# A change to a kernel

A Trainium2 kernel in raw Bass. Each change is traced through the code before it is run; then its result is given, and at the end why.

## The kernel

This version passes the check below. Parts that the changes do not touch are left out, as marked.

~~~python
import concourse.bass as bass
from concourse import mybir
from contextlib import ExitStack
def flamingo_block(nc, io):
    fp32, bf16, i32 = mybir.dt.float32, mybir.dt.bfloat16, mybir.dt.int32
    ALU = mybir.AluOpType
    ACT = mybir.ActivationFunctionType
    AX = mybir.AxisListType
    B, S, D = io["x"].shape
    KEYS = io["ctx_1024"].shape[1]
    F = io["L0_ffn_W_fc"].shape[0]
    RANK = io["L0_ffn_A_fc"].shape[0]
    P = 128
    NH, HD = 16, D // 16
    HG = 4
    G = NH // HG
    QT = S // P
    KT = -(-KEYS // P)
    TAIL = KEYS - (KT - 1) * P
    BANK = 512
    HALF = (KEYS + 1) // 2
    PARTS = 3
# ... lines 23 to 25 left out
    TR = TERMS * HD
    XR = 2 * PARTS
    KR = XR + TR
    FC = F // P
# ... lines 30 to 32 left out
    PLAIN_TOP = 1024.0
    EPS = 1e-5
    QMAX = 127.0
# ... lines 36 to 41 stand in the diff
    def settled(eng, sem_, value):
        eng.wait_ge(sem_, value)
        eng.sem_inc(passed, 1)
    def cuts(width):
        return [(a, min(a + BANK, width)) for a in range(0, width, BANK)]
    with ExitStack() as ctx:
        def sb(name, shape, dt):
            return ctx.enter_context(nc.sbuf_tensor(name, shape, dt))
        def sem(name):
            return ctx.enter_context(nc.semaphore(name))
        ps = ctx.enter_context(nc.psum_tensor("ps", [P, 8, BANK], fp32))
# ... lines 53 to 66 stand in the diff
        b_qk = sb("b_qk", [P, 3], fp32)
        bv_all = sb("bv_all", [P, D], fp32)
        w_o = sb("w_o", [P, G, D], fp32)
# ... lines 70 to 78 stand in the diff
        rng = sb("rng", [P, 4], fp32)
        stat_t = sb("stat_t", [PARTS, 1], fp32)
        stat_d = sb("stat_d", [PARTS, PARTS], fp32)
        allstat = sb("allstat", [P, PARTS], fp32)
        plain = sb("plain", [P, 1], fp32)
        general_i = sb("general_i", [1, 1], i32)
        half_neg = sb("half_neg", [P, B * QT], fp32)
# ... lines 86 to 90 left out
        mx_neg = sb("mx_neg", [P, 2, HG * QT], fp32)
        mx_res = sb("mx_res", [P, 2, HG * QT], fp32)
        mx_bf = sb("mx_bf", [P, 2, HG * QT, PARTS], bf16)
        w_fcT = sb("w_fcT", [P, F], fp32)
# ... lines 95 to 108 stand in the diff
        k_full = pt_flat[:, 0:2 * KEYS].rearrange("p (b k) -> p b k", b=2)
        qn = ot_flat[:, 0:TOK].rearrange("p (t d) -> p t d", d=D)
        qc = ot_flat[:, TOK:2 * TOK].rearrange("p (t d) -> p t d", d=D)
        qsq = ot_flat[:, 2 * TOK:3 * TOK].rearrange("p (t d) -> p t d", d=D)
# ... lines 113 to 118 left out
        mT_res = k_op[:, m_off + 2 * KT * S:m_off + 4 * KT * S].bitcast(fp32)
        mask0 = v_in[:, :, :].rearrange("p t d -> p (t d)")[:, 0:KEYS]
        m0_off = m_off + 4 * KT * S
# ... lines 122 to 127 stand in the diff
        wf_b = v_op[:, 3, 0:4, :, :].rearrange("p t h c -> p (t h c)")
        wf_r = v_in[:, 0:4, :].rearrange("p t d -> p (t d)")
        wp_r = v_in[:, 4:8, :].rearrange("p t d -> p (t d)")
        inv_s = sb("inv_s", [P, 4], fp32)
        a_fc = sb("a_fc", [RANK, D], fp32)
        bl_fc = sb("bl_fc", [P, FC, RANK], fp32)
        a_pj = v_op[0:RANK, 0, 4:8, :, :].rearrange("p t h c -> p (t h c)")
# ... lines 135 to 146 stand in the diff
        passed = sem("passed")
        x_loaded = sem("x_loaded")
        proj_loaded = sem("proj_loaded")
        mask_loaded = sem("mask_loaded")
        ffn_loaded = sem("ffn_loaded")
        wo_loaded = sem("wo_loaded")
        consts = sem("consts")
# ... lines 154 to 160 left out
        xnT_sb = sem("xnT_sb")
# ... lines 162 to 166 left out
        mT_ps = sem("mT_ps")
        mT_sb = sem("mT_sb")
        mT_split = sem("mT_split")
        m0_split = sem("m0_split")
        ext_in = sem("ext_in")
        ext_flag = sem("ext_flag")
        ext_out = sem("ext_out")
        stat_ready = sem("stat_ready")
        stat_ps = sem("stat_ps")
        stat_diag = sem("stat_diag")
        stat_bc = sem("stat_bc")
        flag_ready = sem("flag_ready")
        wq_ready = sem("wq_ready")
# ... lines 180 to 182 left out
        weff_sb = sem("weff_sb")
        v_op_set = sem("v_op_set")
        ctx_loaded = [sem(f"ctx_loaded{p}") for p in range(2)]
        kv_stored = [sem(f"kv_stored{p}") for p in range(2)]
        ctxT_ps = sem("ctxT_ps")
# ... lines 188 to 191 left out
        v_ev = sem("v_ev")
        k_split = sem("k_split")
        kq_loaded = [sem(f"kq_loaded{g}") for g in range(G)]
        v_loaded = sem("v_loaded")
        v_op_ready = sem("v_op_ready")
# ... lines 197 to 202 left out
        s2_ready = sem("s2_ready")
        exp_done = sem("exp_done")
        pv_done = sem("pv_done")
# ... lines 206 to 217 stand in the diff
        h_sb = sem("h_sb")
        out_ps = sem("out_ps")
        out_ready = sem("out_ready")
        out_stored = [sem(f"out_stored{p}") for p in range(2)]
        block = ctx.enter_context(nc.Block())
        TT = (KT + 3) // 4
        CH = cuts(KEYS)
# ... lines 225 to 227 left out
        def _(sp):
            sp.dma_start(x_sb[:, :, :], io["x"].rearrange("b (t p) d -> p (b t) d", p=P)).then_inc(x_loaded, 16)
# ... lines 230 to 233 left out
            sp.dma_start(bv_all[:, :], io["L0_xattn_bv"].rearrange("(a d) -> a d", a=1).to_broadcast([P, D])).then_inc(proj_loaded, 16)
            sp.dma_start(mask_q[:, :, :], io["mask_SxS2_fk0"].rearrange("(t p) k -> p t k", p=P)).then_inc(mask_loaded, 16)
            sp.dma_start(mask0[:, :], io["mask_SxS2_fk0"][0:1, :].to_broadcast([P, KEYS])).then_inc(mask_loaded, 16)
            sp.wait_ge(wq_ready, 1)
            for j in range(HG):
                sp.dma_start(w_o[32 * j:32 * j + HD, :, :],
                             io["L0_xattn_Wo"].rearrange("(g j d) n -> j d g n", g=G, j=HG)[j]).then_inc(wo_loaded, 16)
            sp.dma_start(w_o[HD:HD + 1, 0, :], io["L0_xattn_bo"].rearrange("(a d) -> a d", a=1)).then_inc(wo_loaded, 16)
            sp.wait_ge(m0_split, 1)
            for a in range(PARTS):
                sp.dma_start(ext[PARTS + a:PARTS + a + 1, :], m0_hi[0:1, a * KEYS:(a + 1) * KEYS]).then_inc(ext_in, 16)
# ... lines 245 to 249 left out
            def load_ctx(b, p):
                full = (KT - 1) * P
                sp.dma_start(ctx_in[:, p, 0:KT - 1, :],
                             io["ctx_1024"][b, 0:full, :].rearrange("(t p) d -> p t d", p=P)).then_inc(ctx_loaded[p], 16)
                sp.dma_start(ctx_in[0:TAIL, p, KT - 1, :], io["ctx_1024"][b, full:KEYS, :]).then_inc(ctx_loaded[p], 16)
            def store_kv(b, p):
                for a in range(PARTS):
# ... lines 257 to 280 stand in the diff
                    sp.dma_start(kv_k[XR + HD * r0:XR + HD * (r0 + np_), g, :, :],
                                 k_scr[b, h0:h0 + HG, 0:np_, :, :].rearrange("h a d k -> (a d) h k")).then_inc(kq_loaded[g], 16)
                src = q_scr[h0:h0 + HG, :, :, bass.ds(b * S, S)].rearrange("h t d s -> (t d) h s")
                sp.dma_start(q1_op[XR:KR, g, :, :], src).then_inc(kq_loaded[g], 16)
                sp.dma_start(q2_op[XR:KR, g, :].rearrange("r (h s) -> r h s", h=HG), src).then_inc(kq_loaded[g], 16)
# ... lines 286 to 306 stand in the diff
        @block.gpsimd
        def _(pool):
            n = [0]
            def link(ins):
                n[0] += 1
                ins.then_inc(pool_chain, 1)
                pool.wait_ge(pool_chain, n[0])
# ... lines 314 to 317 left out
            nc.gpsimd.tensor_copy(identb[:, :], ident[:, :]).then_inc(consts, 1)
            link(nc.gpsimd.memset(sel[:, :], 0.0))
            nc.gpsimd.affine_select(out=sel[:, :].rearrange("p (j r) -> p j r", j=HG), in_=sel[:, :].rearrange("p (j r) -> p j r", j=HG),
                                    compare_op=ALU.not_equal, fill=1.0, base=-HD,
                                    pattern=[[-32, HG], [0, 32]], channel_multiplier=1).then_inc(consts, 1)
            link(nc.gpsimd.memset(ones_m[:, :], 0.0))
# ... lines 324 to 330 stand in the diff
            nc.gpsimd.tensor_tensor(ln_rstd[:, :], ln_var[:, :], half_neg[:, :], ALU.pow).then_inc(rstd_ready, 1)
            for t0, t1 in ((0, KT - 1), (KT - 1, KT)):
                rows = P if t0 == 0 else TAIL
# ... lines 334 to 336 left out
                    pool.wait_ge(mT_sb, KT)
                link(nc.gpsimd.tensor_copy(maskT[0:rows, t0:t1, 0, :], full))
                link(nc.gpsimd.tensor_tensor(res, full, maskT[0:rows, t0:t1, 0, :], ALU.subtract))
# ... lines 340 to 346 stand in the diff
            def spread_v(b, g):
                src = v_in[:, :, HD * HG * g:HD * HG * (g + 1)].rearrange("p t (h d) -> p t h d", h=HG)
                nc.gpsimd.tensor_copy(v_op[:, g, 0:KT - 1, :, 0:HD], src[:, 0:KT - 1])
                nc.gpsimd.tensor_copy(v_op[0:TAIL, g, KT - 1, :, 0:HD], src[0:TAIL, KT - 1]).then_inc(v_op_ready, 1)
            def split_max(u, par):
                settled(pool, mx_ready, u + 1)
                nc.gpsimd.tensor_copy(mx_bf[:, par, :, 0], mx_neg[:, par, :]).then_inc(mx_split, 1)
                pool.wait_ge(mx_split, 4 * u + 1)
                nc.gpsimd.tensor_tensor(mx_res[:, par, :], mx_neg[:, par, :], mx_bf[:, par, :, 0], ALU.subtract).then_inc(mx_split, 1)
                settled(pool, mx_split, 4 * u + 2)
# ... lines 357 to 363 stand in the diff
                split_max(nxt, (g + 1) % 2)
                if g == G - 1:
# ... lines 366 to 371 left out
            with pool.Fori(0, B - 1) as i:
                for g in range(G):
# ... lines 374 to 387 stand in the diff
            act.dma_start(wp_in, io["L0_ffn_W_proj"]).then_inc(ffn_loaded, 16)
            act.dma_start(gates[:, 0:1], io["g_xattn"].rearrange("(a d) -> a d", a=1).to_broadcast([P, 1])).then_inc(ffn_loaded, 16)
            act.dma_start(gates[:, 1:2], io["g_ffn"].rearrange("(a d) -> a d", a=1).to_broadcast([P, 1])).then_inc(ffn_loaded, 16)
# ... lines 391 to 396 left out
            act.dma_start(b_pj[:, :], io["L0_ffn_b_proj"].rearrange("(a d) -> a d", a=1).to_broadcast([P, D])).then_inc(ffn_loaded, 16)
            act.wait_ge(ffn_loaded, 160)
            act.activation(tgates[:, :], gates[:, :], ACT.Tanh).then_inc(act_chain, 1)
# ... lines 400 to 402 left out
            nc.scalar.mul(blT_pj[:, :], bank(6)[0:RANK, 0:D], 2.0).then_inc(lora_sb, 1)
            for c in range(4):
                act.wait_ge(xnT_ps, c + 1)
                act.activation(xnT[:, c * BANK:(c + 1) * BANK], bank(c), ACT.Copy).then_inc(xnT_sb, 1)
# ... lines 407 to 414 left out
            for t in range(KT):
                r = key_rows(t)
                act.wait_ge(mT_ps, t + 1)
                act.activation(mT_full[0:r, t * S:(t + 1) * S], bank(4 + t % 2)[0:r, 0:S], ACT.Copy).then_inc(mT_sb, 1)
            act.wait_ge(weff_ps, 1)
            act.activation(w_fcT[:, :], bank(6), ACT.Copy).then_inc(weff_sb, 1)
            act.wait_ge(weff_ps, 2)
            act.activation(w_pjT[:, :, :].rearrange("p c d -> p (c d)"), bank(7), ACT.Copy).then_inc(weff_sb, 1)
# ... lines 423 to 425 left out
            with act.Fori(0, B // 2) as i:
                for p in range(2):
                    b = 2 * i + p
                    def take_ctx(c):
                        m = TT * b + c
                        lo, hi = CH[c]
                        act.wait_ge(v_ps, m + 1)
                        act.wait_ge(ctxT_ps, m + 1)
                        act.activation(ctxT[:, p, lo:hi], bank(c % 2)[:, 0:hi - lo], ACT.Copy).then_inc(ctxT_sb, 1)
                    def take_k(c):
                        m = TT * b + c
                        lo, hi = CH[c]
                        act.wait_ge(k_ps, m + 1)
                        act.activation(k_full[:, p, lo:hi], bank(2 + c % 2)[:, 0:hi - lo], ACT.Identity, bias=b_qk[:, 1:2])
                        act.activation(k_pool[:, p, 0, lo:hi], bank(2 + c % 2)[:, 0:hi - lo], ACT.Identity, bias=b_qk[:, 1:2]).then_inc(k_ev, 1)
                    act.wait_ge(k_split, b + 1)
                    act.wait_ge(kv_stored[p], 80 * (i + 1))
# ... lines 443 to 447 left out
            def take_max(u, g):
                act.wait_ge(mxT_ps, u + 1)
                act.activation(q2_op[0:PARTS, g, :], bank(6 + g % 2)[:, :].bitcast(bf16)[0:PARTS, :], ACT.Copy).then_inc(mxT_sb, 1)
            def unit(i, g, last):
                for t in range(KT):
                    step = KT * (G * i + g) + t
                    r = key_rows(t)
                    slot = (KT * g + t) % 4
                    for h in range(2):
# ... lines 457 to 459 left out
                        act.activation(pt[0:r, slot, h * BANK:(h + 1) * BANK], bank(4 + h)[0:r, :], ACT.Exp).then_inc(exp_done, 1)
# ... lines 461 to 463 left out
            with act.Fori(0, B - 1) as i:
                for g in range(G):
# ... lines 466 to 472 stand in the diff
                    act.wait_ge(xT2_ps, b + 1)
                    act.activation(x_nT[:, p, :], bank(3)[:, 0:S], ACT.Copy).then_inc(xT2_sb, 1)
                    for c in range(FC):
                        if c % 2 == 0:
                            act.wait_ge(h_ps, FC // 2 * b + c // 2 + 1)
# ... lines 478 to 480 left out
        def _(dve):
            n = [0]
            def link(ins):
                n[0] += 1
                ins.then_inc(dve_chain, 1)
# ... lines 486 to 492 stand in the diff
            dve.wait_ge(x_loaded, 16)
            link(nc.vector.reduce_sum(ln_sum[:, :], x_sb[:, :, :], AX.X))
            link(nc.vector.tensor_scalar(ln_mean[:, :], ln_sum[:, :], 1.0 / D, None, ALU.mult))
            link(nc.vector.tensor_tensor(qc[:, :, :], x_sb[:, :, :], bc(ln_mean[:, :]), ALU.subtract))
            link(nc.vector.tensor_tensor(qsq[:, :, :], qc[:, :, :], qc[:, :, :], ALU.mult))
            nc.vector.reduce_sum(ln_var[:, :], qsq[:, :, :], AX.X).then_inc(ln_ready, 1)
# ... lines 499 to 502 left out
            nc.vector.tensor_tensor(qn[:, :, :], qc[:, :, :], bc(ln_rstd[:, :]), ALU.mult).then_inc(xn_ready, 1)
# ... lines 504 to 506 left out
            nc.vector.tensor_tensor(m0_hi[0:1, 2 * KEYS:3 * KEYS], m0_res[0:1, :], m0_hi[0:1, KEYS:2 * KEYS], ALU.subtract).then_inc(m0_split, 1)
# ... lines 508 to 518 left out
            nc.vector.tensor_reduce(stat[:, 1:2], wp_in, AX.X, ALU.max, apply_absolute_value=True).then_inc(stat_ready, 1)
            dve.wait_ge(stat_ps, 1)
            link(nc.vector.reduce_max(stat_t[:, :], bank(5)[0:PARTS, 0:P], AX.X))
            nc.vector.tensor_scalar(stat_d[:, :], ident[0:PARTS, 0:PARTS], stat_t[:, 0:1], None, ALU.mult).then_inc(stat_diag, 1)
# ... lines 523 to 528 left out
            for k, (w, r_) in enumerate(((wf_in, wf_r), (wp_in, wp_r))):
# ... lines 530 to 533 left out
                nc.vector.tensor_tensor(r_, wf_b, w, ALU.add).then_inc(wq_ready, 1)
                dve.wait_ge(wq_ready, 2 + k)
            dve.wait_ge(q_ev, 4)
            nc.vector.tensor_tensor(q_res[:, :], q_full[:, :], q_bf[:, 0, :], ALU.subtract).then_inc(q_split, 1)
# ... lines 538 to 540 left out
            nc.vector.tensor_tensor(q_bf[:, 2, :], q_res[:, :], q_bf[:, 1, :], ALU.subtract).then_inc(q_split, 1)
            dve.wait_ge(ext_in, 48)
            dve.wait_ge(consts, 7)
            nc.vector.tensor_scalar(extf[:, :], ext[:, :], plain[0:XR, 0:1], None, ALU.mult).then_inc(ext_flag, 1)
# ... lines 545 to 548 left out
            with dve.Fori(0, B // 2) as i:
                for p in range(2):
                    b = 2 * i + p
                    dve.wait_ge(kv_stored[p], 80 * (i + 1))
                    for c in range(TT):
                        dve.wait_ge(v_ps, TT * b + c + 1 + 8)
                        tiles = min(4, KT - 4 * c)
                        rows = P if tiles == 4 else TAIL
                        nc.vector.tensor_tensor(v_out[0:rows, p, 4 * c:4 * c + tiles, :],
                                                bank(4 + c % 2)[0:rows, 0:tiles * D].rearrange("p (t d) -> p t d", d=D),
                                                bv_all[0:rows, :].unsqueeze(1).to_broadcast([rows, tiles, D]),
                                                ALU.add).then_inc(v_ev, 1)
                    dve.wait_ge(k_ev, TT * (b + 1) + 2)
                    nc.vector.tensor_tensor(k_res[:, :], k_full[:, p, :], k_pool[:, p, 0, :], ALU.subtract).then_inc(ksub, 1)
                    dve.wait_ge(ksub, 2 * b + 1)
                    nc.vector.tensor_copy(k_pool[:, p, 1, :], k_res[:, :]).then_inc(ksub, 1)
                    dve.wait_ge(ksub, 2 * b + 2)
                    nc.vector.tensor_tensor(k_pool[:, p, 2, :], k_res[:, :], k_pool[:, p, 1, :], ALU.subtract).then_inc(k_split, 1)
            def chunk(i, g, c):
                u = G * i + g
                qh, half = c // 2, c % 2
                lo = half * HALF
# ... lines 571 to 574 left out
                nc.vector.tensor_tensor_reduce(out=two[:, 0:width], in0=two[:, 0:width],
                                               in1=mask_q[:, qh % QT, lo:lo + width], scale=1.0, scalar=-3.4e38,
                                               op0=ALU.add, op1=ALU.max,
                                               accum_out=mx_part[:, g % 2, qh, half:half + 1]).then_inc(s1_done, 1)
                if c == CHUNKS - 1:
# ... lines 580 to 595 stand in the diff
                chunk(0, 1, c)
            with dve.Fori(0, B - 1) as i:
                for g in range(G):
# ... lines 599 to 639 stand in the diff
                for t in range(QT):
                    dve.wait_ge(out_ps, QT * b + t + 1)
                    nc.vector.scalar_tensor_tensor(out=out_sb[:, p, t, :], in0=bank(6 + t)[:, 0:D],
                                                   scalar=tgates[:, 1:2], in1=x_res[:, p, t, :],
# ... lines 644 to 650 stand in the diff
            pe.wait_ge(consts, 7)
            pe.wait_ge(ffn_loaded, 160)
            for c in range(FC):
                m = nc.tensor.transpose(bank(7)[0:RANK, c * P:(c + 1) * P], bl_fc[:, c, :], ident[:, :])
            m.then_inc(lora_ps, 1)
            nc.tensor.transpose(bank(6)[0:RANK, 0:P], bl_pj[:, :], ident[:, :]).then_inc(lora_ps, 1)
# ... lines 657 to 662 left out
            for c in range(4):
                pe.wait_ge(xnT_sb, c + 1)
                nc.tensor.matmul(bank(c), w_qkv[:, 0, :], xnT[:, c * BANK:(c + 1) * BANK], start=True, stop=True).then_inc(q_ps, 1)
# ... lines 666 to 675 left out
            nc.tensor.transpose(bank(5)[0:PARTS, 0:P], stat[:, :], ident[:, :]).then_inc(stat_ps, 1)
            pe.wait_ge(stat_diag, 1)
            nc.tensor.matmul(bank(5)[:, 0:PARTS], ones_f[:, :], stat_d[:, :], start=True, stop=True).then_inc(stat_ps, 1)
# ... lines 679 to 694 left out
            with pe.Fori(0, B // 2) as i:
                for p in range(2):
                    b = 2 * i + p
                    def turn(c):
                        pe.wait_ge(ctxT_sb, TT * b + c + 1)
# ... lines 700 to 702 left out
                        m.then_inc(ctxT_ps, 1)
                    def project(c):
                        n_ = TT * b + c
                        lo, hi = CH[c]
                        pe.wait_ge(ctxT_sb, n_ + 1 + 2)
                        pe.wait_ge(k_ev, n_ + 1)
                        nc.tensor.matmul(bank(2 + c % 2)[:, 0:hi - lo], w_qkv[:, 1, :], ctxT[:, p, lo:hi],
                                         start=True, stop=True).then_inc(k_ps, 1)
                        pe.wait_ge(v_ev, n_ + 1)
# ... lines 712 to 716 left out
                    pe.wait_ge(ctx_loaded[p], 32 * (i + 1))
# ... lines 718 to 723 left out
            def chunk(i, g, c):
                u = G * i + g
                slot = g % G
                qh, half = c // 2, c % 2
                h, qt = qh // QT, qh % QT
                lo = half * HALF
                width = min(HALF, KEYS - lo)
# ... lines 731 to 745 stand in the diff
                m.then_inc(mxT_ps, 1)
            def sweep2(i, g, t, arm):
                slot = g % G
# ... lines 749 to 752 left out
                for k in range(2):
# ... lines 754 to 756 left out
                    if arm == "general":
                        for a in range(PARTS):
                            nc.tensor.matmul(out.rearrange("p (h s) -> p h s", h=2), identb[0:r, 0:r],
# ... lines 760 to 766 stand in the diff
                        m = nc.tensor.matmul(out, ones_m[:, 0:r], q2_op[:, slot, 2 * k * S:(2 * k + 2) * S],
                                             start=False, stop=True)
                    m.then_inc(s2_ready, 1)
            def multiply_v(i, g, t):
                step = KT * (G * i + g) + t
                r = key_rows(t)
                if t == 0:
                    pe.wait_ge(v_op_ready, G * i + g + 1)
                pe.wait_ge(exp_done, 2 * step + 2)
                for h in range(HG):
                    m = nc.tensor.matmul(bank(6 + g % 2)[32 * h:32 * h + 32, 0:S], v_op[0:r, g, t, h, :],
# ... lines 778 to 783 stand in the diff
                    if t + 1 < KT:
# ... lines 785 to 792 stand in the diff
                            chunk(i, ahead, c % CHUNKS)
                    multiply_v(i, g, t)
            def either(body):
                with pe.If(general != 0):
# ... lines 797 to 828 stand in the diff
                    m = nc.tensor.matmul(bank(4 + c // 2)[:, (c % 2) * S:(c % 2 + 1) * S], w_fcT[:, c * P:(c + 1) * P],
                                         x_nT[:, p, :], start=True, stop=True)
                    if c % 2:
                        m.then_inc(h_ps, 1)
                for t in range(QT):
                    for c in range(FC):
                        pe.wait_ge(h_sb, FC * b + c + 1)
                        m = nc.tensor.matmul(bank(6 + t)[:, 0:D], hT[:, p, c, t * P:(t + 1) * P], w_pjT[:, c, :],
                                             start=(c == 0), stop=(c == FC - 1))
# ... lines 838 to 844 stand in the diff
        'L0_ffn_B_fc', 'L0_ffn_W_proj', 'L0_ffn_b_proj', 'L0_ffn_A_proj', 'L0_ffn_B_proj']
def kernel(**inputs):
# ... lines 847 to 852 left out
    for name in _INS:
        a = _np.ascontiguousarray(inputs[name])
        arrays[f"in_{name}"] = a
        io[name] = nc.dram_tensor(f"in_{name}", a.shape, _mybir.dt.from_np(a.dtype), kind="ExternalInput").ap()
    shape = arrays["in_x"].shape
    io["out"] = nc.dram_tensor("out_0", shape, _mybir.dt.float32, kind="ExternalOutput").ap()
# ... lines 859 to 861 left out
~~~

## The check

Each version is built for the chip and then run in the instruction-level simulator with its race detector on. The run must end, and the outputs must be finite and agree with the reference within bounds. A version can fail by a data race, a semaphore race, a deadlock, NaN or inf, wrong values, a read of memory that it has not written, or a refusal by the build. The simulator fills memory that was never written with NaN and refuses most reads of bytes that still belong to an earlier tile.

## Change 1, to the kernel above

~~~diff
--- before.py
+++ after.py
@@ -36,6 +36,8 @@
     MAGIC = 1.5 * 2.0 ** 23
     CHUNKS = 2 * QT * HG
     LEAD = 5
+    R_STEP, INV_STEP, Y_STEP = 2, 3, 7
+    LN_STEPS = (0, 2, 4, 6, 8, 12)
     MX_STEP = 10
     def key_rows(t):
         return P if t < KT - 1 else TAIL
@@ -53,14 +55,15 @@
         def bank(n):
             return ps[:, n, :]
         k_op = sb("k_op", [P, G * HG * KEYS], bf16)
-        q1_op = sb("q1_op", [KR, G, HG, S], bf16)
-        q2_op = sb("q2_op", [KR, G, HG * S], bf16)
+        q1_op = sb("q1_op", [P, G, HG, S], bf16)
+        q2_op = sb("q2_op", [P, G, HG * S], bf16)
         v_in = sb("v_in", [P, KT, D], fp32)
         v_op = sb("v_op", [P, G, KT, HG, 32], fp32)
         mask_q = sb("mask_q", [P, QT, KEYS], fp32)
         maskT = sb("maskT", [P, KT, PARTS, S], bf16)
-        x_sb = sb("x_sb", [P, B * QT, D], fp32)
-        ot = sb("ot", [P, B * G, S], fp32)
+        x_all = sb("x_all", [P, QT + B * QT, D], fp32)
+        x_sb = x_all[:, QT:, :]
+        work = sb("work", [P, B * G * S], fp32)
         pt = sb("pt", [P, 4, HG * S], fp32)
         junk = sb("junk", [P, HALF], fp32)
         w_qkv = sb("w_qkv", [P, 3, D], fp32)
@@ -70,9 +73,8 @@
         sel = sb("sel", [P, P], fp32)
         ident = sb("ident", [P, P], fp32)
         identb = sb("identb", [P, P], bf16)
-        ones_m = sb("ones_m", [KR, P], bf16)
+        ones_m = sb("ones_m", [P, P], bf16)
         ones_f = sb("ones_f", [PARTS, P], fp32)
-        ext = sb("ext", [XR, KEYS], bf16)
         gates = sb("gates", [P, 2], fp32)
         tgates = sb("tgates", [P, 2], fp32)
         stat = sb("stat", [P, PARTS], fp32)
@@ -95,14 +97,17 @@
         w_pjT = sb("w_pjT", [P, FC, D], fp32)
         b_fc = sb("b_fc", [P, FC], fp32)
         b_pj = sb("b_pj", [P, D], fp32)
-        l_sum = sb("l_sum", [P, 2, QT], fp32)
-        l_rstd = sb("l_rstd", [P, 2, QT], fp32)
+        l_sum = sb("l_sum", [P, QT], fp32)
+        l_mean = sb("l_mean", [P, QT], fp32)
+        l_var = sb("l_var", [P, QT], fp32)
+        l_rstd = sb("l_rstd", [P, QT], fp32)
         kv_k = k_op[:, :].rearrange("p (g h k) -> p g h k", g=G, h=HG)
-        k_pool = k_op[:, 0:2 * PARTS * KEYS].rearrange("p (b a k) -> p b a k", b=2, a=PARTS)
-        off = 2 * PARTS * KEYS + (2 * PARTS * KEYS) % 2
-        v_out = k_op[:, off:off + 4 * KT * D].bitcast(fp32).rearrange("p (b t d) -> p b t d", b=2, t=KT)
-        k_res = k_op[:, off + 4 * KT * D:off + 4 * KT * D + 2 * KEYS].bitcast(fp32)
-        ot_flat = ot[:, :, :].rearrange("p u s -> p (u s)")
+        off = 2 * HG * KEYS
+        k_pool = k_op[:, off:off + 2 * PARTS * KEYS].rearrange("p (b a k) -> p b a k", b=2, a=PARTS)
+        v_flat = v_op[:, :, :, :, :].rearrange("p g t h c -> p (g t h c)")
+        v_out = v_flat[:, 0:2 * KT * D].rearrange("p (b t d) -> p b t d", b=2, t=KT)
+        k_res = v_flat[:, 2 * KT * D:2 * KT * D + KEYS]
+        ot_flat = work[:, :]
         ctx_in = ot_flat[:, 0:2 * KT * D].rearrange("p (b t d) -> p b t d", b=2, t=KT)
         ctxT = ot_flat[:, 2 * KT * D:2 * KT * D + 2 * KEYS].rearrange("p (b k) -> p b k", b=2)
         pt_flat = pt[:, :, :].rearrange("p n s -> p (n s)")
@@ -122,6 +127,7 @@
         m0_hi = k_op[:, m0_off:m0_off + PARTS * KEYS]
         m0_res = q_res[:, 0:KEYS]
         extf = junk[:, :].bitcast(bf16)[0:XR, 0:KEYS]
+        ext = v_op[0:XR, 2, 4:KT, :, :].rearrange("p t h c -> p (t h c)").bitcast(bf16)[:, 0:KEYS]
         wf_in = v_op[:, 0, 0:4, :, :].rearrange("p t h c -> p (t h c)")
         wp_in = v_op[:, 1, 0:4, :, :].rearrange("p t h c -> p (t h c)")
         wf_a = v_op[:, 2, 0:4, :, :].rearrange("p t h c -> p (t h c)")
@@ -135,12 +141,19 @@
         bl_pj = sb("bl_pj", [P, RANK], fp32)
         blT_fc = v_op[0:RANK, 1, 4:8, :, :].rearrange("p t h c -> p (t h c)")
         blT_pj = sb("blT_pj", [RANK, D], fp32)
-        v_flat = v_op[:, :, :, :, :].rearrange("p g t h c -> p (g t h c)")
-        x_mid, x_res, x_c, x_n, out_sb = [
-            v_flat[:, k * 2 * QT * D:(k + 1) * 2 * QT * D].rearrange("p (b t d) -> p b t d", b=2, t=QT) for k in range(5)]
-        x_nT = v_flat[:, 10 * QT * D:12 * QT * D].rearrange("p (b s) -> p b s", b=2)
-        otn = pt_flat[:, 0:2 * G * S].rearrange("p (b g s) -> p b g s", b=2, g=G)
-        hT = pt_flat[:, 2 * G * S:2 * G * S + 2 * FC * S].rearrange("p (b c s) -> p b c s", b=2, c=FC)
+        out_sb = v_flat[:, 0:2 * QT * D].rearrange("p (b t d) -> p b t d", b=2, t=QT)
+        x_nT = v_flat[:, 2 * QT * D:4 * QT * D].rearrange("p (b s) -> p b s", b=2)
+        x_nS = v_flat[:, 4 * QT * D:6 * QT * D].rearrange("p (b t d) -> p b t d", b=2, t=QT)
+        x_res = v_flat[:, 6 * QT * D:8 * QT * D].rearrange("p (b t d) -> p b t d", b=2, t=QT)
+        hT = pt_flat[:, 0:2 * FC * S].rearrange("p (b c s) -> p b c s", b=2, c=FC)
+        o_raw = work[:, 0:2 * S].rearrange("p (b s) -> p b s", b=2)
+        o_inv = work[:, 2 * S:3 * S]
+        otn = work[:, 3 * S:3 * S + G * S].rearrange("p (g s) -> p g s", g=G)
+        w0 = 7 * S
+        x_c = work[:, w0:w0 + QT * D].rearrange("p (t d) -> p t d", t=QT)
+        x_q = work[:, w0 + QT * D:w0 + 2 * QT * D].rearrange("p (t d) -> p t d", t=QT)
+        w1 = w0 + 2 * QT * D
+        x_n = work[:, w1:w1 + (1 + B) * QT * D].rearrange("p (t d) -> p t d", d=D)
         k_scr = nc.dram_tensor("k_scr", [B, NH, PARTS, HD, KEYS], bf16, kind="Internal").ap()
         q_scr = nc.dram_tensor("q_scr", [NH, TERMS, HD, B * S], bf16, kind="Internal").ap()
         v_scr = nc.dram_tensor("v_scr", [B, KT, P, D], fp32, kind="Internal").ap()
@@ -206,12 +219,16 @@
         o_done = sem("o_done")
         r_ps = sem("r_ps")
         r_inv = sem("r_inv")
-        otn_sb = sem("otn_sb")
+        o_norm = sem("o_norm")
         y_ps = sem("y_ps")
         mid_ready = sem("mid_ready")
-        mid_sum = sem("mid_sum")
-        mid_rstd = sem("mid_rstd")
+        ln2 = sem("ln2")
+        var2 = sem("var2")
+        rstd2 = sem("rstd2")
         xn2_ready = sem("xn2_ready")
+        work_set = sem("work_set")
+        stage_ready = sem("stage_ready")
+        zeroed = sem("zeroed")
         xT2_ps = sem("xT2_ps")
         xT2_sb = sem("xT2_sb")
         h_ps = sem("h_ps")
@@ -257,24 +274,29 @@
                     sp.dma_start(k_scr[b, :, a, :, :], k_pool[:, p, a, :]).then_inc(kv_stored[p], 16)
                 sp.dma_start(v_scr[b, 0:KT - 1, :, :].rearrange("t p d -> p t d"), v_out[:, p, 0:KT - 1, :]).then_inc(kv_stored[p], 16)
                 sp.dma_start(v_scr[b, KT - 1, 0:TAIL, :], v_out[0:TAIL, p, KT - 1, :]).then_inc(kv_stored[p], 16)
-            sp.wait_ge(xnT_sb, 4)
             sp.wait_ge(q_ps, 4)
             load_ctx(0, 0)
             load_ctx(1, 1)
-            with sp.Fori(0, B // 2) as i:
+            def zero_rows(g):
+                sp.dma_start(kv_k[KR:P, g, :, :], zeros_src).then_inc(zeroed, 16)
+            zeros_src = q1_op[KR:P, :, :, :].rearrange("r g h s -> r (g h s)")[:, 0:KEYS].unsqueeze(1).to_broadcast([P - KR, HG, KEYS])
+            sp.wait_ge(ext_flag, 1)
+            def first_rows(g):
+                sp.dma_start(kv_k[0:XR, g, :, :], extf[:, :].unsqueeze(1).to_broadcast([XR, HG, KEYS])).then_inc(ext_out, 16)
+            for g in range(2):
+                zero_rows(g)
+                first_rows(g)
+            def leave(b, p):
+                settled(sp, k_split, b + 1 + 2)
+                settled(sp, v_ev, TT * (b + 1) + 2)
+                store_kv(b, p)
+            with sp.Fori(0, B // 2 - 1) as i:
                 for p in range(2):
-                    sp.wait_ge(k_split, 2 * i + p + 1 + 2)
-                    sp.wait_ge(v_ev, TT * (2 * i + p + 1) + 2)
-                    store_kv(2 * i + p, p)
-                    sp.wait_ge(ctxT_ps, TT * (2 * i + p + 1))
-                    nxt = (2 * i + p + 2) % B
-                    load_ctx(nxt, p)
+                    settled(sp, ctxT_ps, TT * (2 * i + p + 1))
+                    load_ctx(2 * i + p + 2, p)
+                    leave(2 * i + p, p)
             for p in range(2):
-                sp.wait_ge(kv_stored[p], 80 * (B // 2 + 1))
-                sp.wait_ge(ctx_loaded[p], 32 * (B // 2 + 1))
-            sp.wait_ge(ext_flag, 1)
-            for g in range(G):
-                sp.dma_start(kv_k[0:XR, g, :, :], extf[:, :].unsqueeze(1).to_broadcast([XR, HG, KEYS])).then_inc(ext_out, 16)
+                leave(B - 2 + p, p)
             def load_unit(b, g):
                 h0 = HG * g
                 for r0, np_ in ((0, 3), (3, 2), (5, 1)):
@@ -286,21 +308,28 @@
             def load_v(b):
                 sp.dma_start(v_in[:, 0:KT - 1, :], v_scr[b, 0:KT - 1, :, :].rearrange("t p d -> p t d")).then_inc(v_loaded, 16)
                 sp.dma_start(v_in[0:TAIL, KT - 1, :], v_scr[b, KT - 1, 0:TAIL, :]).then_inc(v_loaded, 16)
+            sp.wait_ge(kv_stored[0], 80 * 2)
+            load_unit(0, 0)
+            load_unit(0, 1)
             load_v(0)
-            for g in range(G):
+            for p in range(2):
+                sp.wait_ge(kv_stored[p], 80 * (B // 2 + 1))
+            for g in range(2, G):
+                zero_rows(g)
+                first_rows(g)
                 load_unit(0, g)
             with sp.Fori(1, B) as i:
                 for g in range(G):
                     if g == 0:
-                        sp.wait_ge(v_op_ready, G * i)
+                        settled(sp, v_op_ready, G * i)
                         load_v(i)
-                    sp.wait_ge(o_done, G * i + g + 1)
+                    settled(sp, o_done, G * i + g + 1)
                     load_unit(i, g)
             def store_out(b, p):
                 sp.dma_start(io["out"][b].rearrange("(t p) d -> p t d", p=P), out_sb[:, p, :, :]).then_inc(out_stored[p], 16)
             with sp.Fori(0, B // 2) as i:
                 for p in range(2):
-                    sp.wait_ge(out_ready, QT * (2 * i + p + 1))
+                    settled(sp, out_ready, QT * (2 * i + p + 1))
                     store_out(2 * i + p, p)
             for p in range(2):
                 sp.wait_ge(out_stored[p], 16 * (B // 2 + 1))
@@ -324,7 +353,8 @@
             nc.gpsimd.memset(ones_m[0:PARTS, :], 1.0).then_inc(consts, 1)
             nc.gpsimd.memset(ones_f[:, :], 1.0).then_inc(consts, 1)
             nc.gpsimd.memset(ext[:, :], 1.0).then_inc(consts, 1)
-            nc.gpsimd.memset(q1_op[0:XR, :, :, :], 0.0).then_inc(consts, 1)
+            nc.gpsimd.memset(q1_op[:, :, :, :], 0.0).then_inc(consts, 1)
+            link(nc.gpsimd.memset(q2_op[:, :, :], 0.0))
             nc.gpsimd.memset(q2_op[0:XR, :, :], 1.0).then_inc(consts, 1)
             pool.wait_ge(ln_ready, 1)
             link(nc.gpsimd.tensor_scalar(ln_var[:, :], ln_var[:, :], 1.0 / D, EPS, ALU.mult, ALU.add))
@@ -340,7 +370,10 @@
                 nc.gpsimd.tensor_copy(maskT[0:rows, t0:t1, 1, :], res).then_inc(mT_split, 1)
                 pool.wait_ge(mT_split, 1 if t0 == 0 else 3)
                 nc.gpsimd.tensor_tensor(maskT[0:rows, t0:t1, 2, :], res, maskT[0:rows, t0:t1, 1, :], ALU.subtract).then_inc(mT_split, 1)
-            pool.wait_ge(weff_sb, 2)
+            for p in range(2):
+                pool.wait_ge(kv_stored[p], 80 * (B // 2 + 1))
+            nc.gpsimd.memset(x_all[:, 0:QT, :], 0.0).then_inc(work_set, 1)
+            nc.gpsimd.memset(work[:, 0:7 * S], 1.0).then_inc(work_set, 1)
             link(nc.gpsimd.memset(v_op[:, :, :, :, :], 0.0))
             nc.gpsimd.memset(v_op[:, :, :, :, HD:HD + 1], 1.0).then_inc(v_op_set, 1)
             pool.wait_ge(v_op_set, 1)
@@ -357,7 +390,20 @@
                 nc.gpsimd.tensor_copy(mx_bf[:, par, :, 1], mx_res[:, par, :]).then_inc(mx_split, 1)
                 pool.wait_ge(mx_split, 4 * u + 3)
                 nc.gpsimd.tensor_tensor(mx_bf[:, par, :, 2], mx_res[:, par, :], mx_bf[:, par, :, 1], ALU.subtract).then_inc(mx_split, 1)
+            def rstd(n_):
+                settled(pool, var2, n_ + 1)
+                nc.gpsimd.tensor_scalar(l_var[:, :], l_sum[:, :], 1.0 / D, EPS, ALU.mult, ALU.add).then_inc(rstd2, 1)
+                pool.wait_ge(rstd2, 2 * n_ + 1)
+                nc.gpsimd.tensor_tensor(l_rstd[:, :], l_var[:, :], half_neg[:, 0:QT], ALU.pow).then_inc(rstd2, 1)
             def unit(i, g, last):
+                u = G * i + g
+                slot = (g - 1) % G
+                if g == 1:
+                    pool.wait_ge(mid_ready, i + 1 + 1)
+                pool.wait_ge(r_inv, u + 1 + 1)
+                nc.gpsimd.tensor_tensor(otn[:, slot, :], o_raw[:, slot % 2, :], o_inv, ALU.mult).then_inc(o_norm, 1)
+                if g == 1:
+                    rstd(i)
                 if last and g == G - 1:
                     return
                 nxt = G * i + g + 1
@@ -374,14 +420,9 @@
                     unit(i, g, False)
             for g in range(G):
                 unit(B - 1, g, True)
-            def rstd(b, p):
-                settled(pool, mid_sum, b + 1)
-                nc.gpsimd.tensor_scalar(l_sum[:, p, :], l_sum[:, p, :], 1.0 / D, EPS, ALU.mult, ALU.add).then_inc(mid_rstd, 1)
-                pool.wait_ge(mid_rstd, 2 * b + 1)
-                nc.gpsimd.tensor_tensor(l_rstd[:, p, :], l_sum[:, p, :], half_neg[:, 0:QT], ALU.pow).then_inc(mid_rstd, 1)
-            with pool.Fori(0, B // 2) as i:
-                for p in range(2):
-                    rstd(2 * i + p, p)
+            pool.wait_ge(r_inv, B * G + 1 + 1)
+            nc.gpsimd.tensor_tensor(otn[:, G - 1, :], o_raw[:, (G - 1) % 2, :], o_inv, ALU.mult).then_inc(o_norm, 1)
+            rstd(B)
         @block.scalar
         def _(act):
             act.dma_start(wf_in.rearrange("p (c d) -> p c d", c=FC), io["L0_ffn_W_fc"].rearrange("(c p) d -> p c d", p=P)).then_inc(ffn_loaded, 16)
@@ -466,7 +507,7 @@
                     unit(i, g, False)
             for g in range(G):
                 unit(B - 1, g, True)
-            act.wait_ge(o_done, B * G + 4)
+            act.wait_ge(xn2_ready, B + 1 + 1)
             with act.Fori(0, B // 2) as i:
                 for p in range(2):
                     b = 2 * i + p
@@ -486,7 +527,8 @@
                 dve.wait_ge(dve_chain, n[0])
             nc.vector.memset(w_o[:, :, :], 0.0).then_inc(wq_ready, 1)
             for s_, d_ in ((ctxT_sb, 2), (k_ev, 2), (v_ps, 8), (v_ev, 2), (k_split, 2), (pv_done, 4), (o_done, 4),
-                           (kv_stored[0], 80), (kv_stored[1], 80), (out_stored[0], 16), (out_stored[1], 16), (otn_sb, 1)):
+                           (kv_stored[0], 80), (kv_stored[1], 80), (out_stored[0], 16), (out_stored[1], 16),
+                           (r_inv, 1), (o_norm, 1), (mid_ready, 1), (xn2_ready, 1)):
                 dve.sem_inc(s_, d_)
             def bc(ap):
                 return ap.unsqueeze(2).to_broadcast([P, B * QT, D])
@@ -580,16 +622,54 @@
                     dve.wait_ge(s1_done, pos + 1)
                     nc.vector.tensor_reduce(mx_neg[:, g % 2, :], mx_part[:, g % 2, :, :], AX.X, ALU.max,
                                             negate=True).then_inc(mx_ready, 1)
+            def invert(u, par):
+                dve.wait_ge(o_norm, u + 1)
+                dve.wait_ge(r_ps, u + 1)
+                nc.vector.reciprocal(o_inv, bank(6 + par)[:, S:2 * S]).then_inc(r_inv, 1)
+            def tiles(ap, n_):
+                return ap[:, QT * n_:QT * (n_ + 1), :] if isinstance(n_, int) else ap[:, bass.ds(QT * n_, QT), :]
+            def take_y(n_):
+                dve.wait_ge(y_ps, n_ + 1)
+                nc.vector.scalar_tensor_tensor(out=tiles(x_all, n_), in0=bank(7)[:, 0:QT * D].rearrange("p (t d) -> p t d", t=QT),
+                                               scalar=tgates[:, 0:1], in1=tiles(x_all, n_),
+                                               op0=ALU.mult, op1=ALU.add).then_inc(mid_ready, 1)
+            def norm_step(n_, k):
+                xm = tiles(x_all, n_)
+                if k == 0:
+                    settled(dve, mid_ready, n_ + 1 + 1)
+                    nc.vector.reduce_sum(l_mean[:, :], xm, AX.X).then_inc(ln2, 1)
+                elif k == 1:
+                    dve.wait_ge(ln2, 4 * n_ + 1)
+                    nc.vector.tensor_scalar(l_mean[:, :], l_mean[:, :], 1.0 / D, None, ALU.mult).then_inc(ln2, 1)
+                elif k == 2:
+                    dve.wait_ge(ln2, 4 * n_ + 2)
+                    nc.vector.tensor_tensor(x_c, xm, l_mean[:, :].unsqueeze(2).to_broadcast([P, QT, D]), ALU.subtract).then_inc(ln2, 1)
+                elif k == 3:
+                    dve.wait_ge(ln2, 4 * n_ + 3)
+                    nc.vector.tensor_tensor(x_q, x_c, x_c, ALU.mult).then_inc(ln2, 1)
+                elif k == 4:
+                    dve.wait_ge(ln2, 4 * n_ + 4)
+                    nc.vector.reduce_sum(l_sum[:, :], x_q, AX.X).then_inc(var2, 1)
+                else:
+                    dve.wait_ge(rstd2, 2 * n_ + 2)
+                    nc.vector.tensor_tensor(tiles(x_n, n_), x_c, l_rstd[:, :].unsqueeze(2).to_broadcast([P, QT, D]),
+                                            ALU.mult).then_inc(xn2_ready, 1)
             def unit(i, g, last):
+                u = G * i + g
                 for t in range(KT):
                     for c in range(chunk_pos(t + LEAD), chunk_pos(t + 1 + LEAD)):
                         ahead = g + 1 + c // CHUNKS
                         if not (last and ahead >= G):
                             chunk(i, ahead, c % CHUNKS)
-                u = G * i + g
+                    if t == INV_STEP:
+                        invert(u, (g - 1) % 2)
+                    if g == 0 and t == Y_STEP + 1:
+                        take_y(i)
+                    if g == 1 and t in LN_STEPS:
+                        norm_step(i, LN_STEPS.index(t))
                 dve.wait_ge(pv_done, KT * (u + 1) + 4)
-                nc.vector.tensor_copy(ot[:, bass.ds(u, 1), :] if not last else ot[:, u:u + 1, :],
-                                      bank(6 + g % 2)[:, 0:S].unsqueeze(1)).then_inc(o_done, 1)
+                dve.wait_ge(o_norm, u + 1)
+                nc.vector.tensor_copy(o_raw[:, g % 2, :], bank(6 + g % 2)[:, 0:S]).then_inc(o_done, 1)
             for c in range(CHUNKS):
                 chunk(0, 0, c)
             for c in range(chunk_pos(LEAD)):
@@ -599,41 +679,17 @@
                     unit(i, g, False)
             for g in range(G):
                 unit(B - 1, g, True)
-            e1 = sem("e1")
+            invert(B * G, 1)
+            take_y(B)
+            for k in range(len(LN_STEPS)):
+                norm_step(B, k)
             e2 = sem("e2")
-            dve.wait_ge(o_done, B * G + 4)
-            def attend(b, p):
-                for k in range(2):
-                    dve.wait_ge(r_ps, 2 * b + k + 1)
-                    inv = junk[:, 0:BANK]
-                    dve.wait_ge(otn_sb, 2 * b + k + 1)
-                    nc.vector.reciprocal(inv, bank(k)).then_inc(r_inv, 1)
-                    dve.wait_ge(r_inv, 2 * b + k + 1)
-                    nc.vector.tensor_tensor(otn[:, p, 2 * k:2 * k + 2, :],
-                                            ot[:, bass.ds(G * b + 2 * k, 2), :],
-                                            inv.rearrange("p (g s) -> p g s", g=2), ALU.mult).then_inc(otn_sb, 1)
-                dve.wait_ge(y_ps, b + 1)
-                nc.vector.scalar_tensor_tensor(out=x_mid[:, p, :, :], in0=bank(2)[:, 0:QT * D].rearrange("p (t d) -> p t d", t=QT),
-                                               scalar=tgates[:, 0:1], in1=x_sb[:, bass.ds(QT * b, QT), :],
-                                               op0=ALU.mult, op1=ALU.add).then_inc(mid_ready, 1)
-                dve.wait_ge(mid_ready, b + 1)
-                nc.vector.reduce_sum(l_sum[:, p, :], x_mid[:, p, :, :], AX.X).then_inc(e1, 1)
-                dve.wait_ge(e1, 4 * b + 1)
-                nc.vector.tensor_scalar(l_sum[:, p, :], l_sum[:, p, :], 1.0 / D, None, ALU.mult).then_inc(e1, 1)
-                dve.wait_ge(e1, 4 * b + 2)
-                nc.vector.tensor_tensor(x_c[:, p, :, :], x_mid[:, p, :, :],
-                                        l_sum[:, p, :].unsqueeze(2).to_broadcast([P, QT, D]), ALU.subtract).then_inc(e1, 1)
-                dve.wait_ge(e1, 4 * b + 3)
-                nc.vector.tensor_tensor(x_n[:, p, :, :], x_c[:, p, :, :], x_c[:, p, :, :], ALU.mult).then_inc(e1, 1)
-                dve.wait_ge(e1, 4 * b + 4)
-                nc.vector.reduce_sum(l_sum[:, p, :], x_n[:, p, :, :], AX.X).then_inc(mid_sum, 1)
+            def stage(b, p):
+                nc.vector.tensor_copy(x_nS[:, p, :, :], tiles(x_n, b + 1)).then_inc(stage_ready, 1)
                 nc.vector.scalar_tensor_tensor(out=x_res[:, p, :, :],
                                                in0=b_pj[:, :].unsqueeze(1).to_broadcast([P, QT, D]),
-                                               scalar=tgates[:, 1:2], in1=x_mid[:, p, :, :],
+                                               scalar=tgates[:, 1:2], in1=tiles(x_all, b + 1),
                                                op0=ALU.mult, op1=ALU.add).then_inc(e2, 1)
-                dve.wait_ge(mid_rstd, 2 * b + 2)
-                nc.vector.tensor_tensor(x_n[:, p, :, :], x_c[:, p, :, :],
-                                        l_rstd[:, p, :].unsqueeze(2).to_broadcast([P, QT, D]), ALU.mult).then_inc(xn2_ready, 1)
             def finish(b, p, i):
                 dve.wait_ge(e2, b + 1)
                 dve.wait_ge(out_stored[p], 16 * (i + 1))
@@ -644,7 +700,7 @@
                                                    op0=ALU.mult, op1=ALU.add).then_inc(out_ready, 1)
             with dve.Fori(0, B // 2) as i:
                 for p in range(2):
-                    attend(2 * i + p, p)
+                    stage(2 * i + p, p)
                     finish(2 * i + p, p, i)
         @block.tensor
         def _(pe):
@@ -731,15 +787,20 @@
                 pos = CHUNKS * u + c
                 if c == 0:
                     pe.wait_ge(kq_loaded[slot], 80 * (i + g // G + 1))
+                    if slot == 2:
+                        pe.wait_ge(ext_out, 64)
+                        pe.wait_ge(zeroed, 64)
                 if not (isinstance(i, int) and pos < 2):
                     pe.wait_ge(s1_done, pos - 1)
                 for k, (a, z) in enumerate(cuts(width)):
                     m = nc.tensor.matmul(ps[:, 2 * half + k, 0:z - a], q1_op[:, slot, h, qt * P:(qt + 1) * P],
-                                         kv_k[0:KR, slot, h, lo + a:lo + z], start=True, stop=True)
+                                         kv_k[:, slot, h, lo + a:lo + z], start=True, stop=True)
                 m.then_inc(s1_ready, 1)
-            def turn_max(u, slot):
+            def turn_max(u, slot, batch):
                 pe.wait_ge(mx_split, 4 * (u + 1))
-                pe.wait_ge(o_done, u + 3)
+                pe.wait_ge(r_inv, u + 1)
+                if slot == 1:
+                    pe.wait_ge(mid_ready, batch + 1 + 1)
                 rows = bank(6 + slot % 2)[:, :].bitcast(bf16)
                 for j in range(HG * QT):
                     m = nc.tensor.transpose(rows[0:PARTS, j * P:(j + 1) * P], mx_bf[:, slot % 2, j, :], identb[:, :])
@@ -760,7 +821,7 @@
                                              maskT[0:r, t, a, :].unsqueeze(1).to_broadcast([r, 2, S]),
                                              start=(a == 0), stop=False)
                     for h in range(2 * k, 2 * k + 2):
-                        m = nc.tensor.matmul(out[:, (h % 2) * S:(h % 2 + 1) * S], kv_k[0:KR, slot, h, t * P:t * P + r],
+                        m = nc.tensor.matmul(out[:, (h % 2) * S:(h % 2 + 1) * S], kv_k[:, slot, h, t * P:t * P + r],
                                              q2_op[:, slot, h * S:(h + 1) * S],
                                              start=(arm != "general"), stop=(arm != "general"))
                     if arm == "general":
@@ -778,6 +839,16 @@
                                          pt[0:r, (KT * g + t) % 4, h * S:(h + 1) * S],
                                          start=(t == 0), stop=(t == KT - 1))
                 m.then_inc(pv_done, 1)
+            def spread_sums(u, par):
+                pe.wait_ge(o_done, u + 4)
+                nc.tensor.matmul(bank(6 + par)[:, S:2 * S], sel[:, :], o_raw[:, par, :], start=True, stop=True).then_inc(r_ps, 1)
+            def project_o(n_):
+                pe.wait_ge(o_norm, G * n_ + 1 + 1)
+                for t in range(QT):
+                    for g in range(G):
+                        m = nc.tensor.matmul(bank(7)[:, t * D:(t + 1) * D], otn[:, g, t * P:(t + 1) * P], w_o[:, g, :],
+                                             start=(g == 0), stop=(g == G - 1))
+                m.then_inc(y_ps, 1)
             def unit(i, g, last, arm):
                 for t in range(KT):
                     final = last and g == G - 1
@@ -785,8 +856,12 @@
                         sweep2(i, g, t + 1, arm)
                     elif not final:
                         sweep2(i, g + 1, 0, arm)
+                    if t == R_STEP:
+                        spread_sums(G * i + g, (g - 1) % 2)
+                    if g == 0 and t == Y_STEP:
+                        project_o(i)
                     if t == MX_STEP and not final:
-                        turn_max(G * i + g + 1, (g + 1) % G)
+                        turn_max(G * i + g + 1, (g + 1) % G, i)
                     for c in range(chunk_pos(t + LEAD), chunk_pos(t + 1 + LEAD)):
                         ahead = g + 1 + c // CHUNKS
                         if not (last and ahead >= G):
@@ -797,32 +872,26 @@
                     body("general")
                 with pe.Else():
                     body("plain")
-            pe.wait_ge(ext_out, 64)
+            pe.wait_ge(ext_out, 32)
+            pe.wait_ge(zeroed, 32)
+            pe.wait_ge(wo_loaded, 80)
+            pe.wait_ge(work_set, 2)
             for c in range(CHUNKS):
                 chunk(0, 0, c)
             for c in range(chunk_pos(LEAD)):
                 chunk(0, 1, c)
-            turn_max(0, 0)
+            turn_max(0, 0, 0)
             either(lambda arm: sweep2(0, 0, 0, arm))
             with pe.Fori(0, B - 1) as i:
                 either(lambda arm: [unit(i, g, False, arm) for g in range(G)])
             either(lambda arm: [unit(B - 1, g, True, arm) for g in range(G)])
-            pe.wait_ge(o_done, B * G + 4)
-            pe.wait_ge(wo_loaded, 80)
-            def attend(b, p):
-                for k in range(2):
-                    nc.tensor.matmul(bank(k).rearrange("p (g s) -> p g s", g=2), sel[:, :], ot[:, bass.ds(G * b + 2 * k, 2), :],
-                                     start=True, stop=True).then_inc(r_ps, 1)
-                pe.wait_ge(otn_sb, 2 * b + 2 + 1)
+            spread_sums(B * G, 1)
+            pe.wait_ge(r_inv, B * G + 1 + 1)
+            project_o(B)
+            def ffn(b, p):
+                pe.wait_ge(stage_ready, b + 1)
                 for t in range(QT):
-                    for g in range(G):
-                        m = nc.tensor.matmul(bank(2)[:, t * D:(t + 1) * D], otn[:, p, g, t * P:(t + 1) * P], w_o[:, g, :],
-                                             start=(g == 0), stop=(g == G - 1))
-                m.then_inc(y_ps, 1)
-            def ffn(b, p):
-                pe.wait_ge(xn2_ready, b + 1)
-                for t in range(QT):
-                    m = nc.tensor.transpose(bank(3)[:, t * P:(t + 1) * P], x_n[:, p, t, :], ident[:, :])
+                    m = nc.tensor.transpose(bank(3)[:, t * P:(t + 1) * P], x_nS[:, p, t, :], ident[:, :])
                 m.then_inc(xT2_ps, 1)
                 pe.wait_ge(xT2_sb, b + 1)
                 for c in range(FC):
@@ -838,7 +907,6 @@
                     m.then_inc(out_ps, 1)
             with pe.Fori(0, B // 2) as i:
                 for p in range(2):
-                    attend(2 * i + p, p)
                     ffn(2 * i + p, p)
 _INS = ['x', 'ctx_1024', 'mask_SxS2_fk0', 'g_xattn', 'g_ffn', 'L0_xattn_Wq', 'L0_xattn_bq', 'L0_xattn_Wk', 'L0_xattn_bk',
         'L0_xattn_Wv', 'L0_xattn_bv', 'L0_xattn_Wo', 'L0_xattn_bo', 'L0_ffn_W_fc', 'L0_ffn_b_fc', 'L0_ffn_A_fc',
~~~

### Trace

1. Hunks in order.
- Constants R_STEP=2, INV_STEP=3, Y_STEP=7 and LN_STEPS.
- q1_op, q2_op and ones_m grow to 128 partitions. x_all gets QT spare tiles in front. `ot` becomes `work`. `ext` loses its tensor.
- l_mean and l_var are added. k_pool moves up in k_op; v_out and k_res move into v_op.
- `ext` is now a view of v_op. The epilogue buffers become views of v_op, pt and work.
- Semaphores o_norm, ln2, var2, rstd2, work_set, stage_ready and zeroed are new.
- SP: zero_rows and first_rows for g=0,1 come early, for g=2,3 late; ctx loads no longer wrap; loads of units 0 and 1 are early.
- Pool: larger memsets, then normalisation and rstd inside `unit`.
- ACT: a new wait before the FFN.
- DVE: credits, `invert`, `take_y`, `norm_step`, `stage`.
- PE: 128-row contraction, spread_sums, project_o, new waits.

2. Sizes. `bank(c)` for c in 4 over BANK columns gives B*S=2048, and the [HG*S] pair of banks gives S=256, so B=8, QT=2, G=4, CHUNKS=16. LN_STEPS reaches 12 and the last V group is one tile, so KT=13 and TT=4. KEYS lies in 1537..1664; 1601 is used below as an example. HD=8, TERMS=6 (the 3,2,1 split), XR=6, KR=54.

3. Space. x_all adds 1024 bytes per partition, the small statistics a few, and the `ext` tensor (about 3202) goes. Widening partitions costs no bytes per partition. There is no growth to sum.

4. Are the new rows 54..127 defined? `memset(q1_op[:, :, :, :], 0.0)`, the linked q2_op memset and `memset(ones_m[:, :], 0.0)` cover them. kv_k[54:128] comes from zeros_src, which SP reads after ext_flag; DVE raises that after consts 7, which counts the q1_op memset. These rows hold zeros.

5. Views. v_out takes 3328 floats of v_op (g=0,1), k_res the start of g=2, `ext` g=2 t=4..12 (1152 floats = 2304 bf16, enough). `ext` is read into extf by DVE before the loop writes k_res. Pool's v_op memset waits 400 on both kv_stored: credit 80 plus four stores of 80. That follows the last read of v_out and, through k_split, of k_res. In work, o_raw, o_inv and otn end at 7S=1792, x_c at 2048, x_q at 2304, x_n at 4608 of 8192. No overlap.

6. The old k_op prologue views (m_off and q_bf) and the waits on their readers are left out, so early writes to kv_k[:, 0:2] against those readers cannot be judged from the printed lines.

7. Does the normalise pipeline have correct counts? u=0: PE t=2 waits o_done 4 (credit 4) and reads o_raw[1], set to 1.0 under work_set. DVE t=3 waits o_norm 1 (credit) and r_ps 1, then r_inv becomes 2. Pool waits r_inv 2 and writes otn slot 3; o_norm becomes 2. PE t=7 waits o_norm 2. take_y(0) makes mid_ready 2, and turn_max for slot 1 at t=10 waits 2 for mid_ready and r_inv. Middle, u=5: spread waits o_done 9 = 4+5, and Pool waits r_inv 7 = 1+6. The end-of-unit o_raw write waits o_norm u+1, which includes the norm of u-1 that read the same parity. Last: spread_sums(32,1) waits 36, r_inv 34 = 1+33, project_o(8) waits 34 = 1+33. All agree.

8. Do banks 6 and 7 collide? spread_sums uses the idle bank, project_o writes bank 7 only when o_norm proves the reciprocal was read, and turn_max waits r_inv and mid_ready. The Trainium skill's page on PSUM makes any two engines on one bank and quadrant an error, and these waits keep them apart.

9. Can the in-unit waits deadlock? At g=1, Pool's rstd needs var2 from DVE t=8, and split_max follows. PE's turn_max at t=10 needs split_max. DVE's step at t=12 needs rstd2, which Pool has already queued. DVE needs no PE action past t=8 to reach var2. No cycle appears.

10. LN counts: ln2 rises 4 per n, the waits are 4n+1..4n+4, var2 n+1, rstd2 2n+2; ACT waits xn2_ready 10 = 1+9. Tile n=0 is finite filler, since x is 0 and EPS is added. x_all tile 1 is batch 0, and `stage` reads tile b+1.

11. The split wait. SP issues `zero_rows(g)` and `first_rows(g)` for g in 0,1, each `.then_inc(zeroed, 16)` or `.then_inc(ext_out, 16)`. It later issues the same two for g in 2,3 on the same two semaphores. PE waits `pe.wait_ge(ext_out, 32)` and `pe.wait_ge(zeroed, 32)` before chunk(0,0). Is the second pair ordered after the first pair has landed? Between them SP waits k_split, v_ev, ctxT_ps, kv_stored[0] 160 and kv_stored[p] 400. None of these counts ext_out or zeroed, and no printed producer of them reads rows 0..5 or 54..127 of kv_k slots 0,1.

12. Is PE's wait over before the second pair is issued? PE reaches it after its K/V loop. SP issues g=2 after kv_stored reaches 400, which follows the same loop, and SP does not wait for PE to pass. So the increments towards 48 and 64 are concurrent with the waits for 32.

13. Could queue order save it? The Trainium skill's page on DMA says completion is not FIFO per issuing engine, and that two DMAs in flight sharing one semaphore can satisfy a threshold before the earlier one has landed. first_rows has 6 partitions, so 10 of its 16 counts arrive at once. Thus 32 on ext_out can be composed of g=0, g=2 and g=3 increments with g=1 incomplete. zeroed is alike (74 partitions, k=2, 14 immediate).

14. Is there a closing wait? chunk waits 64 only `if slot == 2`, while slots 0 and 1 are read before that. kq_loaded[slot] counts only load_unit's DMAs. The removed code waited once for ext_out 64, the total, so no subset could meet it. Elsewhere ctx_loaded, kv_stored and kq_loaded have one semaphore per slot, with each reuse ordered behind the earlier wait.

15. Remaining: kv_stored[0] at 160. b=2's stores need DVE past its own 160 wait, so only b=0 can meet it. `tiles` the number is used before `def tiles` rebinds it. w_o is covered by wo_loaded 80.

16. Weighing: arithmetic, banks and views hold in the printed lines. The fault is that the waits for 32 on ext_out and zeroed can be met by different DMAs. In usual timing the early DMAs land long before, so values would be right, but the ordering is unproved and a race detector should object to the semaphore. Forecast: a semaphore race, with a pass possible if the detector accepts same-queue issue order.

Verdict before the run: it fails with a semaphore race (chance of passing: 32 in 100).

### Result

The version failed with a semaphore race.

~~~text
SemaphoreRace: SP (I-230) increments semaphore 176:zeroed from 32 to 48 and is not ordered after PE (I-3011)'s wait for it >= 32, which can be met by SP (I-86) (incremented it to 16), SP (I-88) (incremented it to 32) and also by SP (I-88) (incremented it to 32) and this update: on hardware the wait may pass after either.
~~~

## Trying a fix

Steps 11 to 13 found it. I-86 and I-88 are the early `zero_rows(g)`, I-230 is `zero_rows(2)`, and I-3011 is PE's `pe.wait_ge(zeroed, 32)`. `ext_out` has the same slip. SP must wait for 32 on both before issuing the late pairs.

~~~diff
--- before.py
+++ after.py
@@ -315,4 +315,6 @@
             for p in range(2):
                 sp.wait_ge(kv_stored[p], 80 * (B // 2 + 1))
+            sp.wait_ge(zeroed, 32)
+            sp.wait_ge(ext_out, 32)
             for g in range(2, G):
                 zero_rows(g)
~~~

Every late increment of `zeroed` and `ext_out` now follows the full 32 that PE counts, so neither threshold can mix early and late DMAs. Each wait counts two DMAs already issued by SP, so it adds no deadlock; the totals stay 64 and no memory is added. The remaining risk is a fault that the stopped run hid later, in the normalise pipeline or the FFN, whose counts agree in the printed lines. Chance of passing: 77 in 100.

The patched version passed the check.

The pass confirms the two SP waits together: the late group starts only when both early totals are complete, so 32 can no longer mix groups. This cures the reported fault: SP must now see the early rows land before it issues the late pairs. "SP must wait" is too strong: a semaphore per group would serve too. No run tried either wait alone, and the patched version was not run on a chip.

## Why change 1 failed

An increment that a wait did not count is safe behind that wait, or behind the increments it counted; the late ones had neither order. Before the change, one wait for the full 64 of `ext_out` protected PE.

Chip harm is unclear: by the Trainium skill's DMA page a semaphore write follows every earlier write of its engine, and the `k_scr` stores, awaited through `kv_stored`, likely span all 16 engines.

The trace in hindsight. The forecast was right, by the right cause. Steps 11, 12 and 14 decided it. Recounted: 32, 48 and 64; 160 and 400; r_inv 34, o_done 36, work ending at 4608 of 8192; k = 2 with 14 immediate, k = 6 with 10. One side remark is off, and nothing rests on it. In step 10 the first tile of `x_all` is 0 only until `take_y(0)` adds the gated projection of the filler, before `norm_step` reads it. Step 13 used the page's warning but left out its strongly ordered write, so its claim about the chip is weaker than it sounds. Step 2's shapes are partly inferred, and TERMS stands on left-out lines; step 6 leaned on left-out lines. The patched version keeps those places, so the result settles step 6's doubt for the simulator only.

To carry over. When the increments of one semaphore are split into an early and a late group, check whether the late group's increments can meet the early wait; if they can, order them behind that wait or behind the increments it counts, or give each group its own semaphore.
